# A change to a kernel

A Trainium2 kernel in raw Bass. Each change is traced through the code before it is run; then its result is given, and at the end why.

## The inputs

From the reference program:

~~~python
kernel_name = 'mk_gnn_preln_d1_gnn_r8_fca230'
_drawn_inputs = setup_inputs
def setup_inputs(seed: int=0):
    np.random.seed(seed)
    _w = jnp.asarray
    def _rec_inputs():
        import jax
        import jax.numpy as jnp
        _gk = jax.random.key(seed)
        x = -0.000202 + 1 * jax.random.normal(jax.random.fold_in(_gk, 1), (6250, 64), jnp.float32)
        _s = jax.random.randint(jax.random.fold_in(_gk, 2), (100000,), 0, 6250, jnp.int32)
        _d = jax.random.randint(jax.random.fold_in(_gk, 3), (100000,), 0, 6250, jnp.int32)
        _loop = jnp.arange(6250, dtype=jnp.int32)
        src = jnp.concatenate([_s, _d, _loop])
        dst = jnp.concatenate([_d, _s, _loop])
        _o = jnp.argsort(dst, stable=True)
        src = src[_o]
        dst = dst[_o]
        edge_attr_64 = -5.16925e-05 + 1.00005 * jax.random.normal(jax.random.fold_in(_gk, 11), (206250, 64), jnp.float32)
        return (x, src, dst, edge_attr_64)
    x, src, dst, edge_attr_64 = _rec_inputs()
    def _L0_gnn_setup():
        import jax, jax.numpy as jnp
        import numpy as np
        N_NODES = 12500
        N_EDGES = 200000
        D = 64
        key = jax.random.key(seed)
        ks = jax.random.split(key, 7)
        x = jax.random.normal(ks[0], (N_NODES, D), dtype=jnp.float32)
        edge_index = jax.random.randint(ks[1], (2, N_EDGES), 0, N_NODES, dtype=jnp.int64)
        edge_attr = jax.random.normal(ks[2], (N_EDGES, D), dtype=jnp.float32)
        s = 1.0 / np.sqrt(D)
        W1 = jax.random.normal(ks[3], (D, D), dtype=jnp.float32) * s
        b1 = jnp.zeros((D,), dtype=jnp.float32)
        W2 = jax.random.normal(ks[4], (D, D), dtype=jnp.float32) * s
        b2 = jnp.zeros((D,), dtype=jnp.float32)
        return {'x': x, 'edge_index': edge_index, 'edge_attr': edge_attr, 'W1': W1, 'b1': b1, 'W2': W2, 'b2': b2}
    _L0_gnn_all = _L0_gnn_setup()
    _L0_gnn_in = {k: v for k, v in _L0_gnn_all.items() if k in ('W1', 'b1', 'W2', 'b2')}
    del _L0_gnn_all
    return {'x': x, 'src': src, 'dst': dst, 'edge_attr_64': edge_attr_64, 'L0_gnn_W1': _L0_gnn_in['W1'], 'L0_gnn_b1': _L0_gnn_in['b1'], 'L0_gnn_W2': _L0_gnn_in['W2'], 'L0_gnn_b2': _L0_gnn_in['b2']}
def setup_inputs(seed=0):
    import zlib
    import numpy as np
    out = dict(_drawn_inputs(seed))
    spreads = {'L0_gnn_b1': (0.0, 0.8), 'L0_gnn_b2': (0.0, 0.8)}
    factors = {}
    for name, (base, spread) in spreads.items():
        noise = np.random.default_rng([zlib.crc32(name.encode()), seed]).standard_normal(out[name].shape)
        drawn = base * np.exp(spread * noise) if base else spread * noise
        out[name] = jnp.asarray(drawn.astype(out[name].dtype))
    for name, factor in factors.items():
        out[name] = (out[name] * factor).astype(out[name].dtype)
    return out
~~~

## The kernel

This version passes the check below. Parts that the changes do not touch are left out, as marked.

~~~python
from contextlib import ExitStack
import numpy as np
import concourse.bass as bass
from concourse import mybir
from concourse.alu_op_type import AluOpType as ALU
ACT = mybir.ActivationFunctionType
F32 = mybir.dt.float32
I32 = mybir.dt.int32
AX_X = mybir.AxisListType.X
P = 128
D = 64
EPS = 1e-5
N_NODES = 6250
N_EDGES = 206250
NODES_PER_PART = -(-N_NODES // P)
NODES_PAD = NODES_PER_PART * P
GROUP = 7
N_GROUPS = NODES_PER_PART // GROUP
assert N_GROUPS * GROUP == NODES_PER_PART
TILES_PER_CHUNK = 13
CHUNK = TILES_PER_CHUNK * P
N_CHUNKS = -(-N_EDGES // CHUNK)
EDGES_PAD = N_CHUNKS * CHUNK
SLOTS = 4
PAIR = 2
PAIRS = SLOTS // PAIR
TURNS = N_CHUNKS // SLOTS
assert TURNS * SLOTS == N_CHUNKS
MARGIN = 8
WIN = 64
AGG_COLS = MARGIN + NODES_PAD + WIN
BLOCK = 64
ENDS = 2
SEGMENT_STEPS = 3
N_BLOCKS = NODES_PAD // BLOCK
BANK = 512
TURN_ROWS = (4, GROUP - 4)
TURNS_BESIDE = ((0, 1, 2, 3), (4, 5), (6,), ())
FIRST_HALF = 4
NEAR_CHUNKS, FAR_CHUNKS = slice(0, 3 * SLOTS), slice(3 * SLOTS, N_CHUNKS)
PART = 192
FIRST_PART_TURN = 2
LOOP_PARTS = TURNS - FIRST_PART_TURN
LOOP_NODES = LOOP_PARTS * PART
LAST_NODES = 46 * P
END_PARTS = ((LOOP_NODES, LAST_NODES), (LAST_NODES, NODES_PAD))
END_COLS = NODES_PAD - LOOP_NODES
PENULT, LAST = LOOP_PARTS, LOOP_PARTS + 1
N_PARTS = LOOP_PARTS + len(END_PARTS)
LAST_CHUNK = -(-LAST_NODES * N_EDGES // (N_NODES * CHUNK)) + 4
assert LOOP_NODES < LAST_NODES and N_CHUNKS - SLOTS < LAST_CHUNK < N_CHUNKS
WEIGHT_LOADS = 6
PE_TILES = (4, 4, 4, 4)
PE_FIRST = (3, 4, 4, 4)
PE_MAX = max(PE_TILES)
PE_TURN = sum(PE_TILES)
assert PE_FIRST[-1] == PE_TILES[-1] and PE_MAX >= max(PE_FIRST)
CAND = GROUP
KEY_BLOCKS = N_GROUPS
DVE_BLOCKS = 2
CAND_BANKS = 4
F16 = mybir.dt.float16
BF16 = mybir.dt.bfloat16
SCALE = 2048.0
assert D ** 0.5 * SCALE < 65504
ROUND = 1.5 * 2.0 ** 23
def pe_tiles(t, u):
    if isinstance(t, int):
        return PE_FIRST[u] if t == 0 else PE_TILES[u]
    return PE_TILES[u]
def pool_tiles(t, u):
    return TILES_PER_CHUNK - pe_tiles(t, u)
def pe_before(t, u, i=0):
    if isinstance(t, int):
        return sum(pe_tiles(c // SLOTS, c % SLOTS) for c in range(t * SLOTS + u)) + i
    return t * PE_TURN + (sum(PE_FIRST) - PE_TURN + sum(PE_TILES[:u]) + i)
def pool_through(t, u):
    if isinstance(t, int):
        return sum(pool_tiles(k, u) for k in range(t + 1))
    return t * pool_tiles(1, u) + pool_tiles(0, u)
def cand_bank(t, u, i):
    if isinstance(t, int) and t == 0:
        return (sum(PE_FIRST[:u]) + i + PE_TURN - sum(PE_FIRST)) % CAND_BANKS
    return (sum(PE_TILES[:u]) + i) % CAND_BANKS
def bank_uses_before(t, u, i):
    if isinstance(t, int):
        used = [pe_before(k // SLOTS, k % SLOTS, j) + 1 for k in range(t * SLOTS + u + 1)
                for j in range(pe_tiles(k // SLOTS, k % SLOTS))
                if (k < t * SLOTS + u or j < i) and cand_bank(k // SLOTS, k % SLOTS, j) == cand_bank(t, u, i)]
        return used[-1] if used else None
    place = sum(PE_TILES[:u]) + i
    same = [q for q in range(place) if q % CAND_BANKS == place % CAND_BANKS]
    if same:
        return pe_before(t, 0, same[-1] + 1)
    return pe_before(t, 0, [q for q in range(PE_TURN) if q % CAND_BANKS == place % CAND_BANKS][-1] + 1 - PE_TURN)
def build(nc, x_rows, x_t, src_t, src_keys, src_cands, dst_t, base_t, edges_t, w1, b1, w2, b2, out):
    h_table = nc.dram_tensor("h_table", [NODES_PAD, D], F32, kind="Internal").ap()
    h_store = h_table.rearrange("(a p b) d -> p a (b d)", a=N_GROUPS, p=P)
    key_table = nc.dram_tensor("key_table", [P, P * PE_MAX], F16, kind="Internal").ap()
    with ExitStack() as ctx:
        def sb(name, shape, dt=F32):
            return ctx.enter_context(nc.sbuf_tensor(name, shape, dt))
        def sem(name):
            return ctx.enter_context(nc.semaphore(name))
        xh = sb("xh", [P, 2 * NODES_PER_PART, D])
        x_a = xh[:, 0:NODES_PER_PART, :]
        h_a = xh[:, NODES_PER_PART:, :]
        edge_sum = x_a.rearrange("p j d -> p (j d)")[:, 0:TILES_PER_CHUNK * D].rearrange("p (r d) -> p r d", d=D)
        x_sq = sb("x_sq", [P, NODES_PER_PART, D])
        part_x = sb("part_x", [D, PART])
        part_z1 = sb("part_z1", [D, PART])
        part_out = sb("part_out", [D, PART])
        end_x = sb("end_x", [D, END_COLS])
        end_z1 = sb("end_z1", [D, END_COLS])
        end_out = sb("end_out", [D, END_COLS])
        row_sum = sb("row_sum", [P, NODES_PER_PART])
        row_mean = sb("row_mean", [P, NODES_PER_PART])
        row_ssq = sb("row_ssq", [P, NODES_PER_PART])
        row_std = sb("row_std", [P, NODES_PER_PART])
        row_rstd = sb("row_rstd", [P, NODES_PER_PART])
        root_seen = sb("root_seen", [P, 1])
        part_ends_i = sb("part_ends_i", [P, N_CHUNKS], I32)
        room = sb("room", [P, N_CHUNKS])
        least_room = sb("least_room", [P, 1])
        last_base = sb("last_base", [P, 1])
        outside_0 = sb("outside_0", [P, 1])
        outside_1 = sb("outside_1", [P, 1])
        eps_col = sb("eps_col", [P, 1])
        iota_i = sb("iota_i", [P, P], I32)
        iota_p = sb("iota_p", [P, 1], I32)
        iota_f = sb("iota_f", [P, P])
        iota_pf = sb("iota_pf", [P, 1])
        ident = sb("ident", [P, P])
        ones_col = sb("ones_col", [P, 1])
        dst_i = sb("dst_i", [P, N_CHUNKS, TILES_PER_CHUNK], I32)
        base_i = sb("base_i", [P, N_CHUNKS], I32)
        base_f = sb("base_f", [P, N_CHUNKS])
        side = sb("side", [P, N_CHUNKS, ENDS, TILES_PER_CHUNK])
        offset = sb("offset", [P, N_CHUNKS, ENDS])
        place = sb("place", [P, N_CHUNKS, ENDS])
        place_max = sb("place_max", [P, 1])
        place_min = sb("place_min", [P, 1])
        side_min = sb("side_min", [P, 1])
        low = sb("low", [P, 1])
        apart = sb("apart", [P, 1])
        outside = sb("outside", [P, 1])
        outside_i = sb("outside_i", [1, 1], I32)
        idx_pair = [sb(f"idx_pair{h}", [P, PAIR, TILES_PER_CHUNK], I32) for h in range(PAIRS)]
        edge_pair = [sb(f"edge_pair{h}", [P, PAIR, TILES_PER_CHUNK, D]) for h in range(PAIRS)]
        idx = [idx_pair[u // PAIR][:, u % PAIR, :] for u in range(SLOTS)]
        edge = [edge_pair[u // PAIR][:, u % PAIR, :, :] for u in range(SLOTS)]
        gath = [sb(f"gath{u}", [P, TILES_PER_CHUNK, D]) for u in range(SLOTS)]
        parts = sb("parts", [P, ENDS, D, TILES_PER_CHUNK])
        msg = parts[:, 0, :, :].rearrange("p d r -> p (d r)").rearrange("p (r d) -> p r d", d=D)
        ends = [sb(f"ends{u}", [P, ENDS, D]) for u in range(SLOTS)]
        onehot = [sb(f"onehot{u}", [P, ENDS, WIN]) for u in range(SLOTS)]
        src_k = sb("src_k", [P, P * PE_MAX], I32)
        key_h = sb("key_h", [P, P * PE_MAX], F16)
        src_c = sb("src_c", [P, N_CHUNKS, PE_MAX], I32)
        cand_mask = sb("cand_mask", [P, N_CHUNKS * PE_MAX, CAND])
        key_iota_i = sb("key_iota_i", [P, KEY_BLOCKS], I32)
        key_iota = sb("key_iota", [P, KEY_BLOCKS])
        key_bias = sb("key_bias", [P, KEY_BLOCKS])
        hot_bias = sb("hot_bias", [P, 1])
        table_hi = sb("table_hi", [P, KEY_BLOCKS, D, CAND], F16)
        table_lo = sb("table_lo", [P, KEY_BLOCKS, D, CAND], F16)
        key_pair = [sb(f"key_pair{h}", [P, PAIR, P * PE_MAX], F16) for h in range(PAIRS)]
        key = [key_pair[u // PAIR][:, u % PAIR, :] for u in range(SLOTS)]
        keyhot = [sb(f"keyhot{i}", [P, KEY_BLOCKS, P * PE_MAX], F16) for i in range(2)]
        quot_k = [keyhot[0][:, 2 * i:2 * i + 2, :].rearrange("p a e -> p (a e)").bitcast(F32) for i in range(2)]
        scratch = x_sq[:, :, :].rearrange("p j d -> p (j d)")[:, 0:4 * N_CHUNKS * PE_MAX]
        src_cf, quot_c0, quot_c1, cand = [
            scratch[:, i * N_CHUNKS * PE_MAX:(i + 1) * N_CHUNKS * PE_MAX].rearrange("p (c r) -> p c r", r=PE_MAX)
            for i in range(4)]
        picked = [sb(f"picked{i}", [P, D, CAND]) for i in range(PE_MAX)]
        agg = sb("agg", [2 * D, AGG_COLS])
        w1_sb = sb("w1_sb", [2 * D, D])
# ... lines 178 to 186 left out
        ps_edge = ctx.enter_context(nc.psum_tensor("ps_edge", [P, 2 * BANK], F32))
        ps = [ctx.enter_context(nc.psum_tensor(f"ps{i}", [P, BANK], F32)) for i in range(2)] + \
            [ps_edge[:, i * BANK:(i + 1) * BANK] for i in range(2)]
        edge_near = ps_edge[:, 0:TILES_PER_CHUNK * D].rearrange("p (r d) -> p r d", d=D)
        ps_cand = [ctx.enter_context(nc.psum_tensor(f"ps_cand{i}", [P, BANK], F32)) for i in range(CAND_BANKS)]
# ... lines 192 to 261 left out
        again_stored = sem("again_stored")
        def gather_rows(u, tiles, signal, released=None):
            for r in range(tiles):
                if released is not None and r in released:
                    nc.gpsimd.wait_ge(cands_ready, released[r])
                    nc.gpsimd.sem_inc(slot_taken, 1)
                nc.gpsimd.indirect_dma_start(
                    out=gath[u][:, r, :], out_offset=None, in_=h_table,
                    in_offset=bass.IndirectOffsetOnAxis(ap=idx[u][:, r:r + 1], axis=0),
                ).then_inc(signal, 16)
        def first(t):
            return isinstance(t, int) and t == 0
        def back(t, u, n):
            turns = (n - u + SLOTS - 1) // SLOTS
            return t - turns, u - n + turns * SLOTS
        def near(t):
            return not first(t)
        def iota_grid(n):
            return iota_f[:, 0:n].unsqueeze(1).to_broadcast([P, TILES_PER_CHUNK, n])
        def alone(t, u):
            return isinstance(t, int) and (t, u) == (TURNS - 1, SLOTS - 1)
        def scatter_window(t, u):
            return ps[1][:, 0:WIN] if alone(t, u) else ps[0][:, u % PAIR * WIN:(u % PAIR + 1) * WIN]
        def scatter_ends(u, bank, signal):
            for k in range(ENDS):
                last = nc.tensor.matmul(bank[k * D:(k + 1) * D, :], ends[u][:, k, :], onehot[u][:, k, :],
                                        start=True, stop=True)
            last.then_inc(signal, 1)
        def scatter_strays(bank, signal):
            for r in range(TILES_PER_CHUNK):
                half = slice(r % 2 * D, r % 2 * D + D)
                last = nc.tensor.matmul(bank[half, 0:BLOCK], msg[:, r, :], stray_hot[:, r, :], start=(r < 2),
                                        stop=(r >= TILES_PER_CHUNK - 2))
            last.then_inc(signal, 1)
        def turn_bank(g, k):
            return g % 2 * len(TURN_ROWS) + k
        def centre(engine, g):
            return engine.tensor_tensor(x_a[:, group_rows(g), :], x_a[:, group_rows(g), :],
                                        row_mean[:, group_rows(g)].unsqueeze(2).to_broadcast([P, GROUP, D]),
                                        ALU.subtract)
        def group_rows(g):
            return slice(g * GROUP, (g + 1) * GROUP)
        def first_layer(nodes, n, out, done):
            nc.tensor.matmul(out, w1_sb[:, :], agg[:, bass.ds(nodes + MARGIN, n)], start=True,
                             stop=True).then_inc(done, 1)
        def first_relu(out, bank, ready):
            nc.scalar.activation(out, bank, ACT.Relu, bias=b1_sb[:, 0:1]).then_inc(ready, 1)
        def second_layer(z1, out, done):
            nc.tensor.matmul(out, w2_sb[:, :], z1, start=True, stop=True).then_inc(done, 1)
        def add_residual(out, x, bank, ready):
            nc.vector.scalar_tensor_tensor(out=out, in0=bank, scalar=b2_sb[:, 0:1], in1=x, op0=ALU.add,
                                           op1=ALU.add).then_inc(ready, 1)
        part_bank = [ps[1][0:D, k * PART:(k + 1) * PART] for k in range(2)]
        def end_cols(part):
            start, stop = END_PARTS[part - LOOP_PARTS]
            return slice(start - LOOP_NODES, stop - LOOP_NODES)
        def end_bank(part, layer):
            start, stop = END_PARTS[part - LOOP_PARTS]
            return ps_cand[2 * (part - LOOP_PARTS) + layer][0:D, 0:stop - start]
        def first_end_layer(part, done):
            first_layer(END_PARTS[part - LOOP_PARTS][0], END_PARTS[part - LOOP_PARTS][1] - END_PARTS[part - LOOP_PARTS][0],
                        end_bank(part, 0), done)
        block = ctx.enter_context(nc.Block())
        @block.sync
        def _(sp):
# ... lines 327 to 345 left out
            def load_pair(t, h):
# ... lines 347 to 353 left out
                for u in range(h * PAIR, end):
                    sp.wait_ge(gathered[u], 16 * pool_through(t - 1, u) if isinstance(t, int) else
                               t * (16 * pool_tiles(1, u)) + 16 * (pool_tiles(0, u) - pool_tiles(1, u)))
                sp.dma_start(idx_pair[h][:, :, :], src_t[:, rows, :]).then_inc(idx_loaded[h], 16)
# ... lines 358 to 368 left out
            sp.dma_start(part_x[:, :], x_t[:, 0:PART]).then_inc(part_loaded, 16)
            with sp.Fori(FIRST_PART_TURN + 1, TURNS) as t:
                for h in range(PAIRS):
                    load_pair(t, h)
# ... lines 373 to 380 left out
            def store_end(part, ready, count, stored):
                sp.wait_ge(ready, count)
                sp.dma_start(out[:, END_PARTS[part - LOOP_PARTS][0]:END_PARTS[part - LOOP_PARTS][1]],
                             end_out[:, end_cols(part)]).then_inc(stored, 16)
# ... lines 385 to 407 left out
        def _(pool):
# ... lines 409 to 411 left out
            part_ends = part_ends_i[:, :].rearrange("p (t u) -> p t u", u=SLOTS)
            nc.gpsimd.iota(part_ends[:, :, 0:1], [[PART, TURNS], [0, 1]], base=-PART, channel_multiplier=0
                           ).then_inc(part_ends_made, 1)
            nc.gpsimd.iota(part_ends[:, :, 1:SLOTS], [[PART, TURNS], [0, SLOTS - 1]], base=0, channel_multiplier=0
                           ).then_inc(part_ends_made, 1)
            for g in range(N_GROUPS):
# ... lines 418 to 423 left out
            def gather_chunk(t, u):
                pool.wait_ge(idx_loaded[u // PAIR], t * 16 + 16)
                pool.wait_ge(summed, t * SLOTS + (u + 1 - SLOTS))
                old_t, old_u = back(t, u, 2)
                n, m = pool_tiles(t, u), pe_tiles(old_t, old_u)
                gather_rows(u, n, gathered[u], {i * n // m: pe_before(old_t, old_u, i) + 1 for i in range(m)})
            with pool.Fori(1, TURNS) as t:
                for u in range(SLOTS):
                    gather_chunk(t, u)
# ... lines 433 to 441 left out
        def _(act):
# ... lines 443 to 449 left out
            def mean(g):
                act.wait_ge(dve_sums, g + 1)
                nc.scalar.activation(row_mean[:, group_rows(g)], row_sum[:, group_rows(g)], ACT.Copy,
                                     scale=1.0 / D).then_inc(mean_ready, 1)
            def square(g):
                act.wait_ge(centred, g + 1)
                nc.scalar.activation(x_sq[:, group_rows(g), :], x_a[:, group_rows(g), :], ACT.Square
                                     ).then_inc(squared, 1)
            def deviation(groups):
                j = slice(groups[0] * GROUP, (groups[-1] + 1) * GROUP)
                act.wait_ge(summed_sq, groups[-1] + 1)
                nc.scalar.activation(row_std[:, j], row_ssq[:, j], ACT.Sqrt, bias=eps_col[:, 0:1],
                                     scale=1.0 / D).then_inc(std_ready, 1)
# ... lines 463 to 478 left out
            def copy_turned(g):
                for k, n in enumerate(TURN_ROWS):
                    b = sum(TURN_ROWS[:k])
                    act.wait_ge(turned, g * len(TURN_ROWS) + k + 1)
                    nc.scalar.activation(agg_rows[:, g, b:b + n, :],
                                         ps[turn_bank(g, k)][0:D, 0:n * P].rearrange("d (b p) -> d b p", p=P),
                                         ACT.Copy).then_inc(turned_copied, 1)
            def copy_edges(t, u):
                act.wait_ge(edge_loaded[u // PAIR], t * 16 + 16)
                nc.scalar.activation(edge_near, edge[u], ACT.Copy).then_inc(edge_copied, 1)
            def compare_keys(t, u):
                n = pe_tiles(t, u) * P
                act.wait_ge(key_loaded[u // PAIR], t * 16 + 16)
                act.wait_ge(cands_ready, pe_before(*back(t, u, 1)))
                for a in range(DVE_BLOCKS, KEY_BLOCKS):
                    last = nc.scalar.activation(keyhot[u % 2][:, a, 0:n], key[u][:, P * PE_MAX - n:], ACT.Abs,
                                                bias=key_bias[:, a:a + 1])
                last.then_inc(key_distances, 1)
                act.wait_ge(key_distances, t * SLOTS + (u + 1 - SLOTS))
                nc.scalar.activation(keyhot[u % 2][:, DVE_BLOCKS:, 0:n], keyhot[u % 2][:, DVE_BLOCKS:, 0:n], ACT.Relu,
                                     bias=hot_bias[:, 0:1], scale=-1.0 / SCALE).then_inc(act_hots, 1)
            def copy_next(t, u):
                act.wait_ge(parted, t * SLOTS + u)
                copy_edges(t, u)
# ... lines 503 to 513 left out
            act.wait_ge(weights_loaded, 16 * WEIGHT_LOADS)
            with act.Fori(FIRST_PART_TURN, TURNS) as t:
                for u in range(SLOTS):
                    if u == SLOTS - 1:
# ... lines 518 to 520 left out
                    copy_next(*back(t, u, 1))
            copy_next(TURNS - 1, SLOTS - 1)
            act.wait_ge(layer1_done, PENULT + 1)
            first_relu(end_z1[:, end_cols(PENULT)], end_bank(PENULT, 0), z1_ready)
# ... lines 525 to 538 left out
        def _(dve):
            steps = [0]
            def then(ins):
                steps[0] += 1
                ins.then_inc(dve_step, 1)
                dve.wait_ge(dve_step, steps[0])
# ... lines 545 to 548 left out
            nc.vector.tensor_copy(key_iota[:, :], key_iota_i[:, :])
            nc.vector.tensor_scalar(key_bias[:, :], key_iota_i[:, :], -1.0, None, ALU.mult).then_inc(key_bias_made, 1)
            nc.vector.tensor_copy(iota_pf[:, :], iota_p[:, :])
            then(nc.vector.tensor_copy(iota_f[:, :], iota_i[:, :]))
            nc.vector.tensor_scalar(ident[:, :], iota_f[:, :], iota_pf[:, 0:1], None,
                                    ALU.is_equal).then_inc(ident_made, 1)
            def quotient(out, steps_of, n):
                then(nc.vector.tensor_scalar(steps_of[0], n, 1.0 / CAND, -(CAND // 2) / CAND, ALU.mult, ALU.add))
                then(nc.vector.tensor_scalar(steps_of[1], steps_of[0], ROUND, None, ALU.add))
                return nc.vector.tensor_scalar(out, steps_of[1], -ROUND, None, ALU.add)
            def compare_keys(t, u):
                n = pe_tiles(t, u) * P
                dve.wait_ge(key_loaded[u // PAIR], t * 16 + 16)
                if u >= 2 or not first(t):
                    dve.wait_ge(cands_ready, pe_before(*back(t, u, 1)))
                for a in range(KEY_BLOCKS if first(t) else DVE_BLOCKS):
                    last = nc.vector.tensor_scalar(keyhot[u % 2][:, a, 0:n], key[u][:, P * PE_MAX - n:],
                                                   key_iota[:, a:a + 1], 1.0 / SCALE, ALU.is_equal, ALU.mult)
                last.then_inc(keyhot_ready, 1)
# ... lines 568 to 573 left out
            def square_sums(g):
                dve.wait_ge(squared, g + 1)
                nc.vector.tensor_reduce(row_ssq[:, group_rows(g)], x_sq[:, group_rows(g), :], AX_X,
                                        ALU.add).then_inc(summed_sq, 1)
            def inverse(half, groups):
                j = slice(groups[0] * GROUP, (groups[-1] + 1) * GROUP)
                dve.wait_ge(std_ready, half + 1)
                then(nc.vector.reciprocal(row_rstd[:, j], row_std[:, j]))
            def scaled(g):
                nc.vector.scalar_tensor_tensor(
                    out=h_a[:, group_rows(g), :], in0=x_a[:, group_rows(g), :], scalar=0.0,
                    in1=row_rstd[:, group_rows(g)].unsqueeze(2).to_broadcast([P, GROUP, D]),
                    op0=ALU.max, op1=ALU.mult).then_inc(h_ready, 1)
            for g in range(FIRST_HALF + 1):
                square_sums(g)
# ... lines 589 to 604 left out
            def candidate_masks(chunks):
                tiles = slice(chunks.start * PE_MAX, chunks.stop * PE_MAX)
                n = tiles.stop - tiles.start
                return nc.vector.tensor_tensor(cand_mask[:, tiles, :],
                                               cand[:, chunks, :].rearrange("p c r -> p (c r)").unsqueeze(2)
                                               .to_broadcast([P, n, CAND]),
                                               iota_f[:, 0:CAND].unsqueeze(1).to_broadcast([P, n, CAND]),
                                               ALU.is_equal)
            def candidate_numbers():
                then(nc.vector.tensor_copy(src_cf[:, :, :], src_c[:, :, :]))
                then(quotient(quot_c0[:, :, :], (quot_c0[:, :, :], quot_c1[:, :, :]), src_cf[:, :, :]))
                then(nc.vector.scalar_tensor_tensor(out=cand[:, :, :], in0=quot_c0[:, :, :], scalar=-float(CAND),
                                                    in1=src_cf[:, :, :], op0=ALU.mult, op1=ALU.add))
            def sides(chunks, k):
                r = k * (TILES_PER_CHUNK - 1)
                then(nc.vector.tensor_tensor(side[:, chunks, k, :], dst_i[:, chunks, :], dst_i[:, chunks, r:r + 1]
                                             .to_broadcast([P, chunks.stop - chunks.start, TILES_PER_CHUNK]),
                                             ALU.is_equal))
            def window_places(chunks):
                then(nc.vector.tensor_tensor(offset[:, chunks, :], dst_i[:, chunks, 0:TILES_PER_CHUNK:TILES_PER_CHUNK - 1],
                                             base_i[:, chunks].unsqueeze(2)
                                             .to_broadcast([P, chunks.stop - chunks.start, ENDS]), ALU.subtract))
                nc.vector.tensor_copy(place[:, chunks, 0], offset[:, chunks, 0])
                then(nc.vector.scalar_tensor_tensor(out=place[:, chunks, 1], in0=side[:, chunks, 0, TILES_PER_CHUNK - 1],
                                                    scalar=0.5, in1=offset[:, chunks, 1], op0=ALU.mult, op1=ALU.add))
            def covered_edges():
                then(nc.vector.tensor_tensor(stray[:, :, :], side[:, :, 0, :], side[:, :, 1, :], ALU.max))
            def least_covered():
                then(nc.vector.tensor_reduce(side_min[:, :], stray[:, :, :], mybir.AxisListType.XY, ALU.min))
            def outside_edges():
                then(nc.vector.tensor_reduce(place_max[:, :], place[:, :, :], mybir.AxisListType.XY, ALU.max))
                then(nc.vector.tensor_reduce(place_min[:, :], place[:, :, :], mybir.AxisListType.XY, ALU.min))
                then(nc.vector.tensor_copy(base_f[:, :], base_i[:, :]))
                dve.wait_ge(part_ends_made, 2)
                then(nc.vector.tensor_tensor(room[:, :], base_i[:, :], part_ends_i[:, :], ALU.subtract))
                then(nc.vector.tensor_reduce(least_room[:, :], room[:, :], AX_X, ALU.min))
                then(nc.vector.tensor_reduce(last_base[:, :], base_f[:, LAST_CHUNK:], AX_X, ALU.min))
                then(nc.vector.tensor_scalar(low[:, :], place_min[:, :], 0.0, None, ALU.is_lt))
                then(nc.vector.scalar_tensor_tensor(out=apart[:, :], in0=side_min[:, :], scalar=1.0,
                                                    in1=low[:, :], op0=ALU.is_lt, op1=ALU.max))
                then(nc.vector.scalar_tensor_tensor(out=outside_0[:, :], in0=place_max[:, :], scalar=float(WIN),
                                                    in1=apart[:, :], op0=ALU.is_ge, op1=ALU.max))
                then(nc.vector.scalar_tensor_tensor(out=outside_1[:, :], in0=least_room[:, :],
                                                    scalar=0.0, in1=outside_0[:, :],
                                                    op0=ALU.is_lt, op1=ALU.max))
                nc.vector.scalar_tensor_tensor(out=outside[:, :], in0=last_base[:, :],
                                               scalar=float(LAST_NODES + MARGIN), in1=outside_1[:, :],
                                               op0=ALU.is_lt, op1=ALU.max).then_inc(outside_ready, 1)
            def combine(t, u, between=None, ready=None):
                c = t * SLOTS + u
                if u > 0 or not first(t):
                    dve.wait_ge(selected, pe_before(t, u))
                for i in range(pe_tiles(t, u)):
                    buf = cand_bank(t, u, i)
                    mask = cand_mask[:, bass.ds(c * PE_MAX + (PE_MAX - pe_tiles(t, u) + i), 1), :]
                    dve.wait_ge(cands_ready, pe_before(t, u, i) + 1)
                    nc.vector.tensor_tensor(picked[i][:, :, :],
                                            ps_cand[buf][:, 0:D * CAND].rearrange("p (d b) -> p d b", b=CAND),
                                            mask.to_broadcast([P, D, CAND]), ALU.mult).then_inc(masked, 1)
                    if ready is not None:
                        segment_step(i, *ready)
                    dve.wait_ge(masked, pe_before(t, u, i) + 1)
                    nc.vector.tensor_reduce(gath[u][:, pool_tiles(t, u) + i, :], picked[i][:, :, :], AX_X,
                                            ALU.add).then_inc(selected, 1)
                if between is not None:
                    dve.wait_ge(layer2_done, between - (FIRST_PART_TURN - 1))
                    dve.wait_ge(part_loaded, between * 16 - 16 * (FIRST_PART_TURN - 1))
                    add_residual(part_out[:, :], part_x[:, :], part_bank[1], out_ready)
                if ready is not None:
                    for step in range(pe_tiles(t, u), SEGMENT_STEPS):
                        segment_step(step, *ready)
                if u % 2 and not first(t):
                    dve.wait_ge(scattered, c - SLOTS + 1)
                nc.vector.tensor_tensor(onehot[u][:, :, :], iota_f[:, 0:WIN].unsqueeze(1).to_broadcast([P, ENDS, WIN]),
                                        place[:, bass.ds(c, 1), :].rearrange("p c k -> p (c k)").unsqueeze(2)
                                        .to_broadcast([P, ENDS, WIN]),
                                        ALU.is_equal).then_inc(onehot_ready, 1)
            def sum_edges(t, u):
                if near(t):
                    dve.wait_ge(edge_copied, t * SLOTS + (u + 1 - SLOTS))
                else:
                    dve.wait_ge(edge_loaded[u // PAIR], t * 16 + 16)
                dve.wait_ge(gathered[u], 16 * pool_through(t, u) if isinstance(t, int) else
                            t * (16 * pool_tiles(1, u)) + 16 * pool_tiles(0, u))
                dve.wait_ge(selected, pe_before(t, u, pe_tiles(t, u)))
                if u > 0 or not first(t):
                    dve.wait_ge(parted, t * SLOTS + u)
                nc.vector.tensor_tensor(edge_near if near(t) else edge_sum, gath[u][:, :, :],
                                        edge_near if near(t) else edge[u], ALU.add).then_inc(summed, 1)
            def part_edges(t, u):
                dve.wait_ge(summed, t * SLOTS + u + 1)
                if u > 0 or not first(t):
                    dve.wait_ge(ends_ready, t * SLOTS + u)
                for k in range(ENDS):
                    last = nc.vector.scalar_tensor_tensor(
                        out=parts[:, k, :, :], in0=(edge_near if near(t) else edge_sum).rearrange("p r d -> p d r"),
                        scalar=0.0,
                        in1=side[:, bass.ds(t * SLOTS + u, 1), k, :].rearrange("p c r -> p (c r)").unsqueeze(1)
                        .to_broadcast([P, D, TILES_PER_CHUNK]), op0=ALU.max, op1=ALU.mult)
                last.then_inc(parted, 1)
            def add_parts(t, u):
                dve.wait_ge(parted, t * SLOTS + u + 1)
                nc.vector.tensor_reduce(ends[u][:, :, :], parts[:, :, :, :], AX_X, ALU.add).then_inc(ends_ready, 1)
            def segment_step(step, t, u):
                if step == 0:
                    sum_edges(t, u)
                elif step == 1:
                    part_edges(t, u)
                elif step == 2:
                    add_parts(t, u)
            def window_base(t, u):
                return dve.value_load(base_i[0:1, bass.ds(t * SLOTS + u, 1)], min_val=0, max_val=N_NODES - 1)
            def accumulate(t, u, base=None, scattered_through=0):
                if base is None:
                    base = window_base(t, u)
                dve.wait_ge(scattered, t * SLOTS + (u + 1 + scattered_through))
                dve.wait_ge(accumulated, t * SLOTS + u + 1)
                window = bass.ds(base + MARGIN, WIN)
                nc.vector.tensor_tensor(agg[:, window], agg[:, window],
                                        scatter_window(t, u), ALU.add).then_inc(accumulated, 1)
            def chunk(t, u, since=2, between=None, late=(6, 5)):
                if since > 0:
                    compare_keys(t, u)
                if u % 2:
                    for n in late:
                        accumulate(*back(t, u, n), scattered_through=n - late[-1])
                if since >= 1:
                    combine(*back(t, u, 1), between, back(t, u, 2) if since >= 2 else None)
            dve.wait_ge(meta_loaded, 16 * 3)
            candidate_numbers()
            then(candidate_masks(slice(0, SLOTS)))
            for k in range(ENDS):
                sides(NEAR_CHUNKS, k)
            window_places(NEAR_CHUNKS)
            compare_keys(0, 1)
            combine(0, 0)
            then(candidate_masks(slice(SLOTS, N_CHUNKS)))
            chunk(0, 2, late=())
            chunk(0, 3, late=())
            dve.wait_ge(odd_half_zeroed, 1)
            nc.vector.memset(agg[0:D, 0:MARGIN], 0.0)
            dve.wait_ge(turned_copied, N_GROUPS * len(TURN_ROWS))
            nc.vector.memset(agg[0:D, MARGIN + NODES_PAD:], 0.0).then_inc(accumulated, 1)
            for u in range(SLOTS):
                chunk(1, u, late=(5,) if u == 1 else (6, 5))
                if u < ENDS:
                    sides(FAR_CHUNKS, u)
                if u == ENDS:
                    window_places(FAR_CHUNKS)
            covered_edges()
            least_covered()
            outside_edges()
            dve.wait_ge(weights_loaded, 16 * WEIGHT_LOADS)
            with dve.Fori(FIRST_PART_TURN, TURNS) as t:
                for u in range(SLOTS):
                    chunk(t, u, between=t if u == SLOTS - 1 else None)
            accumulate(TURNS - 2, SLOTS - 1, scattered_through=1)
            accumulate(TURNS - 1, 0)
            combine(TURNS - 1, SLOTS - 1, None, (TURNS - 1, SLOTS - 2))
            bases = [window_base(TURNS - 1, u) for u in range(SLOTS)]
            for step in range(SEGMENT_STEPS):
                segment_step(step, TURNS - 1, SLOTS - 1)
            dve.wait_ge(outside_counted, 1)
            nc.vector.tensor_copy(outside_i[0:1, 0:1], ps_cand[3][0:1, BANK - 1:BANK]).then_inc(flag_ready, 1)
            accumulate(TURNS - 1, 1, bases[1], 1)
            accumulate(TURNS - 1, 2, bases[2])
            accumulate(TURNS - 1, 3, bases[3])
            dve.wait_ge(accumulated, 1 + N_CHUNKS)
            dve.wait_ge(layer2_done, PENULT + 1)
            add_residual(end_out[:, end_cols(PENULT)], end_x[:, end_cols(PENULT)], end_bank(PENULT, 1), out_ready)
            dve.wait_ge(flag_ready, 1)
            flag = dve.value_load(outside_i[0:1, 0:1], min_val=0, max_val=P)
            with dve.If(flag > 0):
                dve.wait_ge(out_stored, 16 * LAST)
                nc.vector.tensor_scalar(offset[:, :, :], place[:, :, :], 0.0, None, ALU.is_ge).then_inc(g_step, 1)
                dve.wait_ge(g_step, 1)
                nc.vector.scalar_tensor_tensor(out=offset[:, :, :], in0=place[:, :, :], scalar=float(WIN),
                                               in1=offset[:, :, :], op0=ALU.is_lt, op1=ALU.mult).then_inc(g_step, 1)
                dve.wait_ge(g_step, 2)
                for k, seen in enumerate((stray, stray_lo)):
                    nc.vector.tensor_tensor(seen[:, :, :], side[:, :, k, :], offset[:, :, k].unsqueeze(2)
                                            .to_broadcast([P, N_CHUNKS, TILES_PER_CHUNK]), ALU.mult).then_inc(g_step, 1)
                dve.wait_ge(g_step, 4)
                nc.vector.tensor_tensor(stray_lo[:, :, :], stray[:, :, :], stray_lo[:, :, :], ALU.max).then_inc(g_step, 1)
                dve.wait_ge(g_step, 5)
                nc.vector.scalar_tensor_tensor(out=stray_lo[:, :, :], in0=dst_i[:, :, :], scalar=1.0,
                                               in1=stray_lo[:, :, :], op0=ALU.add, op1=ALU.mult).then_inc(g_step, 1)
                dve.wait_ge(g_step, 6)
                nc.vector.tensor_tensor(stray[:, :, :], dst_i[:, :, :], stray_lo[:, :, :], ALU.subtract).then_inc(g_step, 1)
                dve.wait_ge(g_step, 7)
                nc.vector.memset(stray_lo[:, 0, 0:1], 0.0).then_inc(g_free, 1)
                with dve.Fori(0, N_CHUNKS) as c:
                    nc.vector.tensor_copy(stray_rel[:, :],
                                          stray[:, bass.ds(c, 1), :].rearrange("p c r -> p (c r)")).then_inc(g_step, 1)
                    dve.wait_ge(g_edge_loaded, c * 16 + 16)
                    dve.wait_ge(g_gathered, c * (16 * TILES_PER_CHUNK) + 16 * TILES_PER_CHUNK)
                    nc.vector.tensor_tensor(edge_sum, gath[0][:, :, :], edge[0],
                                            ALU.add).then_inc(g_summed, 1)
                    dve.wait_ge(g_msg, c + 1)
                    nc.vector.memset(stray_lo[:, 0, 0:1], 0.0).then_inc(g_free, 1)
                    with dve.Fori(0, N_BLOCKS) as b:
                        done = c * N_BLOCKS + b
                        dve.wait_ge(g_step, done + c + 8)
                        nc.vector.tensor_tensor(stray_hot, iota_grid(BLOCK),
                                                stray_rel[:, :].unsqueeze(2).to_broadcast([P, TILES_PER_CHUNK, BLOCK]),
                                                ALU.is_equal).then_inc(g_onehot, 1)
                        dve.wait_ge(g_onehot, done + 1)
                        nc.vector.tensor_scalar(stray_rel[:, :], stray_rel[:, :], -float(BLOCK), None,
                                                ALU.add).then_inc(g_step, 1)
                        dve.wait_ge(g_scattered, done + 1)
                        block = bass.ds(b * BLOCK + MARGIN, BLOCK)
                        nc.vector.tensor_tensor(agg[:, block], agg[:, block], ps[0][:, 0:BLOCK], ALU.add).then_inc(g_accumulated, 1)
                        dve.wait_ge(g_accumulated, done + 1)
                with dve.Fori(0, LOOP_PARTS) as k:
                    dve.wait_ge(again_layer2, k + 1)
                    dve.wait_ge(again_loaded, k * 16 + 16)
                    add_residual(part_out[:, :], part_x[:, :], part_bank[1], again_out)
                dve.wait_ge(again_layer2, PENULT + 1)
                add_residual(end_out[:, end_cols(PENULT)], end_x[:, end_cols(PENULT)], end_bank(PENULT, 1), again_out)
            dve.wait_ge(layer2_done, LAST + 1)
            add_residual(end_out[:, end_cols(LAST)], end_x[:, end_cols(LAST)], end_bank(LAST, 1), out_ready)
        @block.tensor
        def _(pe):
            def turn_h(g):
                pe.wait_ge(ident_made, 1)
                pe.wait_ge(h_ready, g + 1)
                for k, n in enumerate(TURN_ROWS):
                    if g >= 2:
                        pe.wait_ge(turned_copied, (g - 2) * len(TURN_ROWS) + k + 1)
                    for i in range(n):
                        last = nc.tensor.transpose(ps[turn_bank(g, k)][0:D, i * P:(i + 1) * P],
                                                   h_a[:, g * GROUP + sum(TURN_ROWS[:k]) + i, :], ident[:, :])
                    last.then_inc(turned, 1)
            def first_candidates():
                pe.wait_ge(keyhot_ready, 1)
                for a in range(KEY_BLOCKS):
                    pe.wait_ge(table_made, a + 1)
                    for i in range(pe_tiles(0, 0)):
                        for half in (table_hi, table_lo):
                            last = nc.tensor.matmul(ps_cand[cand_bank(0, 0, i)][:, 0:D * CAND],
                                                    keyhot[0][:, a, i * P:(i + 1) * P],
                                                    half[:, a, :, :].rearrange("p d b -> p (d b)"),
                                                    start=(a == 0 and half is table_hi),
                                                    stop=(a == KEY_BLOCKS - 1 and half is table_lo))
                        if a == KEY_BLOCKS - 1:
                            last.then_inc(cands_ready, 1)
            def candidates(t, u, between=None):
                c = t * SLOTS + u
                pe.wait_ge(keyhot_ready, c + 1)
                if not first(t):
                    pe.wait_ge(act_hots, c + 1)
                for i in range(pe_tiles(t, u)):
                    if i == 1 and between is not None:
                        pe.wait_ge(z1_ready, between - (FIRST_PART_TURN - 1))
                        pe.sem_inc(second_begun, 1)
                        second_layer(part_z1[:, :], part_bank[1], layer2_done)
                    bank = ps_cand[cand_bank(t, u, i)]
                    uses = bank_uses_before(t, u, i)
                    if uses is not None:
                        pe.wait_ge(masked, uses)
                    for a in range(KEY_BLOCKS):
                        for half in (table_hi, table_lo):
                            last = nc.tensor.matmul(bank[:, 0:D * CAND], keyhot[u % 2][:, a, i * P:(i + 1) * P],
                                                    half[:, a, :, :].rearrange("p d b -> p (d b)"),
                                                    start=(a == 0 and half is table_hi),
                                                    stop=(a == KEY_BLOCKS - 1 and half is table_lo))
                    last.then_inc(cands_ready, 1)
            def scatter_chunk(t, u):
                c = t * SLOTS + u
                pe.wait_ge(onehot_ready, c + 1)
                if u % PAIR and not alone(t, u):
                    pe.wait_ge(accumulated, c + 1)
                pe.wait_ge(ends_ready, c + 1)
                scatter_ends(u, scatter_window(t, u), scattered)
# ... lines 879 to 889 left out
            def pair(t, u, layer):
                candidates(t, u, t if layer and u >= PAIR else None)
                candidates(t, u + 1)
                scatter_chunk(*back(t, u, 3))
                scatter_chunk(*back(t, u, 2))
                if layer and u < PAIR:
                    first_layer(t * PART - FIRST_PART_TURN * PART, PART, part_bank[0], layer1_done)
            for u in range(0, SLOTS, PAIR):
                pair(1, u, False)
            pe.wait_ge(weights_loaded, 16 * WEIGHT_LOADS)
            with pe.Fori(FIRST_PART_TURN, TURNS) as t:
                for u in range(0, SLOTS, PAIR):
                    pair(t, u, True)
            scatter_chunk(TURNS - 1, 1)
            pe.wait_ge(accumulated, 1 + LAST_CHUNK)
            pe.wait_ge(masked, pe_before(TURNS, 0))
            first_end_layer(PENULT, layer1_done)
            pe.wait_ge(outside_ready, 1)
            nc.tensor.matmul(ps_cand[3][0:1, BANK - 1:BANK], outside[:, :], ones_col[:, :], start=True,
                             stop=True).then_inc(outside_counted, 1)
            scatter_chunk(TURNS - 1, 2)
            pe.wait_ge(out_ready, LOOP_PARTS)
            scatter_chunk(TURNS - 1, 3)
            pe.wait_ge(z1_ready, PENULT + 1)
            second_layer(end_z1[:, end_cols(PENULT)], end_bank(PENULT, 1), layer2_done)
# ... lines 915 to 938 left out
def kernel(x, src, dst, edge_attr_64, L0_gnn_W1, L0_gnn_b1, L0_gnn_W2, L0_gnn_b2):
# ... lines 940 to 945 left out
    src = np.concatenate([np.asarray(src), np.zeros(extra, np.int32)])
    src_pe = src.reshape(N_CHUNKS, P, TILES_PER_CHUNK)[:, :, -PE_MAX:].transpose(0, 2, 1)
    src_keys = np.zeros((P, PE_MAX * P), np.int32)
    src_keys[:N_CHUNKS] = src_pe.reshape(N_CHUNKS, PE_MAX * P)
    dst = np.concatenate([np.asarray(dst), np.asarray(dst)[N_EDGES - 1:].repeat(extra)])
    edges = np.full((EDGES_PAD, D), -1e30, np.float32)
# ... lines 952 to 968 left out
    args = [nc.dram_tensor(name, a.shape, mybir.dt.from_np(a.dtype), kind="ExternalInput").ap()
            for name, a in arrays.items()]
    args.append(nc.dram_tensor("out", [D, NODES_PAD], F32, kind="ExternalOutput").ap())
    build(nc, *args)
    got = run_bass_kernel_spmd(nc, [arrays], core_ids=[0]).results[0]["out"]
    return np.ascontiguousarray(got.reshape(D, NODES_PAD).T[:N_NODES])
~~~

## The check

Each version is built for the chip and then run in the instruction-level simulator with its race detector on. The run must end, and the outputs must be finite and agree with the reference within bounds. A version can fail by a data race, a semaphore race, a deadlock, NaN or inf, wrong values, a read of memory that it has not written, or a refusal by the build. The simulator fills memory that was never written with NaN and refuses most reads of bytes that still belong to an earlier tile. The race detector takes semaphore waits and drains, with what follows from them, as order. Queue order serves between TensorE's matmuls and transposes, except in the row-tile case below; on another engine it does not order a compute instruction's write after an earlier compute instruction's read, whatever the distance. It also counts as data races, when nothing orders them, two engines on one PSUM bank and 32-partition quadrant, reads included; two matmuls from different row tiles of one tiling mode into one bank and quadrant; and two Pool instructions in which different Q7 cores both read or both write the same 16 partitions, the cores being counted from each operand's start partition. A wait on an engine's compute instruction covers its earlier compute instructions. Most reads of SBUF or PSUM bytes last written under another tensor's name are refused, padding included.

## Change 1, to the kernel above

~~~diff
--- before.py
+++ after.py
@@ -50,11 +50,11 @@
 LAST_CHUNK = -(-LAST_NODES * N_EDGES // (N_NODES * CHUNK)) + 4
 assert LOOP_NODES < LAST_NODES and N_CHUNKS - SLOTS < LAST_CHUNK < N_CHUNKS
 WEIGHT_LOADS = 6
-PE_TILES = (4, 4, 4, 4)
+PE_TILES = (4, 5, 4, 4)
 PE_FIRST = (3, 4, 4, 4)
 PE_MAX = max(PE_TILES)
 PE_TURN = sum(PE_TILES)
-assert PE_FIRST[-1] == PE_TILES[-1] and PE_MAX >= max(PE_FIRST)
+assert PE_FIRST[-1] == PE_TILES[-1] and PE_MAX >= max(*PE_FIRST, 0)
 CAND = GROUP
 KEY_BLOCKS = N_GROUPS
 DVE_BLOCKS = 2
@@ -78,10 +78,13 @@
     if isinstance(t, int):
         return sum(pool_tiles(k, u) for k in range(t + 1))
     return t * pool_tiles(1, u) + pool_tiles(0, u)
+def place_bank(place):
+    whole = PE_TURN // CAND_BANKS * CAND_BANKS
+    return place % CAND_BANKS if place < whole else (place - whole + CAND_BANKS // 2) % CAND_BANKS
 def cand_bank(t, u, i):
     if isinstance(t, int) and t == 0:
-        return (sum(PE_FIRST[:u]) + i + PE_TURN - sum(PE_FIRST)) % CAND_BANKS
-    return (sum(PE_TILES[:u]) + i) % CAND_BANKS
+        return place_bank(sum(PE_FIRST[:u]) + i + PE_TURN - sum(PE_FIRST))
+    return place_bank(sum(PE_TILES[:u]) + i)
 def bank_uses_before(t, u, i):
     if isinstance(t, int):
         used = [pe_before(k // SLOTS, k % SLOTS, j) + 1 for k in range(t * SLOTS + u + 1)
@@ -89,10 +92,10 @@
                 if (k < t * SLOTS + u or j < i) and cand_bank(k // SLOTS, k % SLOTS, j) == cand_bank(t, u, i)]
         return used[-1] if used else None
     place = sum(PE_TILES[:u]) + i
-    same = [q for q in range(place) if q % CAND_BANKS == place % CAND_BANKS]
+    same = [q for q in range(place) if place_bank(q) == place_bank(place)]
     if same:
         return pe_before(t, 0, same[-1] + 1)
-    return pe_before(t, 0, [q for q in range(PE_TURN) if q % CAND_BANKS == place % CAND_BANKS][-1] + 1 - PE_TURN)
+    return pe_before(t, 0, [q for q in range(PE_TURN) if place_bank(q) == place_bank(place)][-1] + 1 - PE_TURN)
 def build(nc, x_rows, x_t, src_t, src_keys, src_cands, dst_t, base_t, edges_t, w1, b1, w2, b2, out):
     h_table = nc.dram_tensor("h_table", [NODES_PAD, D], F32, kind="Internal").ap()
     h_store = h_table.rearrange("(a p b) d -> p a (b d)", a=N_GROUPS, p=P)
@@ -758,9 +761,9 @@
             with dve.Fori(FIRST_PART_TURN, TURNS) as t:
                 for u in range(SLOTS):
                     chunk(t, u, between=t if u == SLOTS - 1 else None)
+            combine(TURNS - 1, SLOTS - 1, None, (TURNS - 1, SLOTS - 2))
             accumulate(TURNS - 2, SLOTS - 1, scattered_through=1)
             accumulate(TURNS - 1, 0)
-            combine(TURNS - 1, SLOTS - 1, None, (TURNS - 1, SLOTS - 2))
             bases = [window_base(TURNS - 1, u) for u in range(SLOTS)]
             for step in range(SEGMENT_STEPS):
                 segment_step(step, TURNS - 1, SLOTS - 1)
~~~

### Trace

1. The hunks, in order.
 - Constants: `PE_TILES` becomes (4, 5, 4, 4). `PE_MAX` goes 4→5 and `PE_TURN` 16→17. This resizes src_k, key_h, src_c, cand_mask, key_pair, keyhot, picked and key_table. The assert gains a 0.
 - New `place_bank`, used in `cand_bank`: the choice of ps_cand bank.
 - `bank_uses_before`: PE's wait values on `masked`.
 - DVE tail: `combine(30, 3, ...)` moves before the accumulates of (29,3) and (30,0). It touches picked, gath[3], ends[2], onehot[3], edge_near and their semaphores.

2. Constants. N_CHUNKS=124, TURNS=31, sum(PE_FIRST)=15. The assert holds: 4==4 and 5≥4. The scratch view needs 4·124·5=2480 floats of x_sq's 3136. `quot_k` takes 2·640 fp16, which is 640 floats, the size of src_k. These close.

3. Space. Growth per partition: src_k 512, key_h 256, src_c 496, cand_mask 3472, key_pair 1024, keyhot 3584, picked 1792; 11136 B in all. The printed tensors, with about 0.3 KB assumed for w2 and biases, come to about 206100 B against about 208 KiB. The definitions of stray, stray_lo, stray_rel and stray_hot are left out. Two separate [P,124,13] fp32 tensors would add 12896 B and overflow; views would not. `stray_hot` is passed bare, as the view `edge_sum` is, and x_a and h_a are cut from one tensor `xh`, which could hold views wider than either half. So views are the likelier reading, but the question stays partly open.

4. Bank map. `whole`=16, so places 0..15 map to place%4 and place 16 to (0+2)%4=2. In a steady turn u=0 uses 0,1,2,3; u=1 uses 0,1,2,3,0; u=2 uses 1,2,3,0; u=3 uses 1,2,3,2. In turn 0 the offset is 2: (0,0) uses 2,3,0; (0,1) and (0,2) use 1,2,3,0; (0,3) uses 1,2,3,2. Turn 0 therefore ends on place 16 as the others do.

5. Do the `masked` waits cover every reuse? With symbolic t, (t,0) i=0 finds no earlier place; the last bank-0 place is 12, giving `pe_before(t, 0, -4)` = 17t−6. Place 12 of turn t−1 ends at 17(t−1)−2+13 = 17t−6, equal. (t,0) i=2 has place 16 last, giving 17t−2, the whole previous turn. (t,1) i=4 is place 8 and waits for place 4. (t,3) i=3 is place 16 and waits for place 14. Turn 1 goes through the integer branch, which scans the real history with the same `cand_bank`. Each bank is thus rewritten only after DVE's multiply has read it.

6. Now two chunks reuse a bank inside themselves. Can PE wait for a DVE step that waits for PE? For (t,1), i=4 needs the multiply of (t,1) i=0, inside `combine(t,1)` in `chunk(t,2)`. Before it DVE runs `chunk(t,1)`, whose accumulates (t−2,3) and (t−1,0) were scattered in pair(t−1,2), and `compare_keys(t,2)`, which of PE's work waits only for candidates through (t,0). Nothing there needs PE work behind (t,1) i=4. Later, onehot in the same combine waits for scatter (t−1,1); PE reaches that once i=4 is done. No cycle.

7. For (t,3), i=3 needs the multiply of (t,3) i=1, in `combine(t,3)` in `chunk(t+1,0)`. Earlier, `chunk(t,3)` accumulates (t−1,1) and (t−1,2), scattered in pair(t,0). Its `layer2_done` wait is met by `candidates(t,2)` at i=1. Between multiplies 0 and 1, `sum_edges(t,2)` needs edge_copied, which follows the parting of (t,1) in `combine(t,2)`, and gather (t,2), released by candidates (t,0). None needs (t,3) i=3. The left-out `load_pair` waits are not judged.

8. The last turn. In the old tail order `accumulate(29,3,scattered_through=1)` would wait for scattered≥121, but PE issues scatters (29,3) and (30,0) after `candidates(30,3)`, whose i=3 now waits for a multiply in `combine(30,3)`. That would be a cycle. The moved combine breaks it: multiply i=1 runs first, PE finishes i=3, then scatters. `scatter_chunk(29,3)` needs accumulated≥120, given by (29,2) in `chunk(30,3)`. The combine's onehot[3] waits scattered≥120, met then.

9. Does the moved combine lose an ordering that the accumulates gave? onehot[3] has its own wait for scatter 119. ends[2] was last read by scatter 118, already waited for by `accumulate(29,2)`. `sum_edges(30,2)` waits for edge_copied and parted. gath[3] was read at (29,3), followed by a summed wait. ends[3] is rewritten only after `accumulate(29,3)` has waited for 121. PE writes ps[0] while DVE uses ps_cand and ps_edge. These close.

10. After that `scatter_chunk(30,1)` waits accumulated≥122, met after (30,0). `first_end_layer` waits accumulated≥122 (LAST_CHUNK=121) and masked≥525 = 15+30·17, all multiplies. The end banks are then free.

11. Turn 0 now differs from later turns at u=1 (4 against 5). Does a symbolic formula touch (0,1)? Pool's `back(t,u,2)` at t=1 gives (0,2) and (0,3): symbolic counts 7 and 11, real 3+4=7 and 3+4+4=11. `pool_through` for u=1 is 8t+9, which is right. For Pool's u=3 the release keys are i·9//5 = 0,1,3,5,7, distinct. The left-out user of `slot_taken` is not judged.

12. Turn 0 on PE: `candidates(0,3)` i=3 waits for a multiply in `chunk(1,0)`, and DVE first waits turned_copied≥14. If PE turned a group after (0,3), this would hang. The PE lines that order this are left out, but `TURNS_BESIDE` has () as its fourth entry, which points to all turns coming earlier.

13. Data alignment. Keys are the last five tiles; `key[u][:, P * PE_MAX - n:]` takes the last n, and the mask index adds `PE_MAX - pe_tiles + i`. For u=1 that is 0..4, otherwise 1..4 (2..4 at (0,0)). gath[1] rows 8..12 come from DVE and 0..7 from Pool. Only written keyhot columns 0:n are read. picked[4] is allocated and guarded by `selected`. Segment steps 3 and 4 do nothing. The host code for src_cands is partly left out.

14. Weighing. The riskiest new access is PE's second write of a bank within one chunk; `pe.wait_ge(masked, uses)` orders it, and the moved combine prevents the tail cycle. No fault is visible in the printed lines. The remaining doubt is the SBUF total, then unseen waits. The forecast is a pass.

Verdict before the run: it passes the check (chance of passing: 80 in 100).

### Result

The version passed the check. It also gave the right result on a Trainium2 chip.

## Why change 1 passed

A near version deadlocked:

~~~text
DeadlockException: Deadlock detected!
simulate(): machine quiescent with 33 timeline(s) still parked — deadlock:
  core 0 I-1968: parked on SemWait { wait: SyncWait { sync_type: semaphore, id: 159, ant_name: Some("scattered"), wait_mode: sem_ge_imm, wait_value: Some(121), wait_reg: None }, receive_overhead_ns: 11 }
  core 0 I-233: parked on SemWait { wait: SyncWait { sync_type: semaphore, id: 175, ant_name: Some("out_ready"), wait_mode: sem_ge_imm, wait_value: Some(30), wait_reg: None }, receive_overhead_ns: 0 }
[cut]
~~~

From that version to this one:

~~~diff
--- before.py
+++ after.py
@@ -762,7 +762,7 @@
                 for u in range(SLOTS):
                     chunk(t, u, between=t if u == SLOTS - 1 else None)
+            combine(TURNS - 1, SLOTS - 1, None, (TURNS - 1, SLOTS - 2))
             accumulate(TURNS - 2, SLOTS - 1, scattered_through=1)
             accumulate(TURNS - 1, 0)
-            combine(TURNS - 1, SLOTS - 1, None, (TURNS - 1, SLOTS - 2))
             bases = [window_base(TURNS - 1, u) for u in range(SLOTS)]
             for step in range(SEGMENT_STEPS):
~~~

The riskiest place is chunk (30,3), whose four tiles now use `ps_cand` banks 1, 2, 3, 2. PE's second write of bank 2 must follow DVE's multiply out of the first. `pe.wait_ge(masked, uses)` orders that with `uses` = 523 (15 + 29·17 + 13 + 2). When DVE's loop ends, `masked` stands at 521, so multiplies 522 and 523 can come only from `combine(TURNS - 1, SLOTS - 1, ...)`.

With that call first, DVE makes them. PE then finishes the candidates and issues scatters (29,3) and (30,0), the 120th and 121st.

In the near version `accumulate(TURNS - 2, SLOTS - 1, scattered_through=1)` came first and waits for 29·4 + 3 + 1 + 1 = 121 on `scattered`. That is the value at which I-1968 is parked. PE, issuing in program order, stood before both scatters, so `scattered` was at 119. PE's own parked wait is likely among the lines cut. The `out_ready` wait at 30 is likely the store of the part `PENULT`, starved behind DVE.

The rule comes from the code: an engine's blocking waits run in its program order. In the kernel before the change, (30,3) used banks 0, 1, 2, 3 once each, so PE needed no multiply of that combine and the old order ended.

The trace in hindsight. The forecast was right. Step 8 decided it: it found the cycle of the old tail order and the moved call that breaks it, before any message was shown.

One step is partly false. Step 13 says "For u=1 that is 0..4" and "gath[1] rows 8..12 come from DVE". At (0,1) `PE_FIRST` gives 4 tiles, so the mask index runs 1..4, DVE fills rows 9..12 and Pool 0..8; the finding stands.

Step 3 guessed that the stray buffers are views, step 12 leaned on `TURNS_BESIDE` for PE order left out, and steps 7, 11 and 13 left `load_pair`, `slot_taken` and the host array unjudged. The pass settles that the build fits and that these do not hang or spoil values on the paths that the run took.

To carry over. When a change makes one chunk reuse a PSUM bank within itself, check, in the tail after the loop as well, that the consumer's release of that bank comes before any wait of the consumer on work the producer issues after the second write.
